# A change to a kernel

A Trainium2 kernel in raw Bass. Each change is traced through the code before it is run; then its result is given, and at the end why.

## The inputs

The reference program's inputs, by name, type and shape:

~~~text
x: float32 [4, 1024, 256]
ctx_768: float32 [4, 77, 192]
mask_BxS2_bk0: bool [4, 77]
g_xattn: float32 [2]
g_ffn: float32 [2]
L0_xattn_ln_x_g: float32 [192]
L0_xattn_ln_x_b: float32 [192]
L0_xattn_ln_l_g: float32 [256]
L0_xattn_ln_l_b: float32 [256]
L0_xattn_qn_g: float32 [64]
L0_xattn_kn_g: float32 [64]
L0_xattn_Wq: float32 [256, 256]
L0_xattn_Wkv: float32 [512, 192]
L0_xattn_Wlkv: float32 [512, 256]
L0_xattn_Wo: float32 [256, 256]
L0_xattn_bo: float32 [256]
L0_ffn_Wr: float32 [256, 64]
L0_ffn_br: float32 [64]
L0_ffn_Wup: float32 [64, 256, 64]
L0_ffn_bup: float32 [64, 64]
L0_ffn_Wgate: float32 [64, 256, 64]
L0_ffn_bgate: float32 [64, 64]
L0_ffn_Wdown: float32 [64, 64, 256]
L0_ffn_bdown: float32 [64, 256]
L1_xattn_Wq: float32 [256, 1024]
L1_xattn_Wk: float32 [192, 1024]
L1_xattn_Wv: float32 [192, 1024]
L1_xattn_Wo: float32 [1024, 256]
L1_xattn_bo: float32 [256]
L1_ffn_clip_x: float32 [1]
L1_ffn_clip_down: float32 [1]
L1_ffn_w_gate: float32 [704, 256]
L1_ffn_w_up: float32 [704, 256]
L1_ffn_w_down: float32 [256, 704]
~~~

## The kernel

This version passes the check below. Parts that the changes do not touch are left out, as marked.

~~~python
from contextlib import ExitStack
import concourse.bass as bass
from concourse import mybir
ALU = mybir.AluOpType
ACT = mybir.ActivationFunctionType
F32 = mybir.dt.float32
F16 = mybir.dt.float16
BF16 = mybir.dt.bfloat16
U32 = mybir.dt.uint32
U8 = mybir.dt.uint8
X = mybir.AxisListType.X
EPS = 1e-5
MAGIC = 12582912.0
NJ = 1232
WORDS = 53100
class Lane:
    def __init__(self, e, sems, name):
        self.e, self.sems, self.name, self.n, self.passed = e, sems, name, 0, {}
    def wait_ge(self, name, value):
        if value > self.passed.get(name, 0):
            self.e.wait_ge(self.sems[name], value)
            self.passed[name] = value
# ... lines 23 to 67 left out
def build(nc, I, out):
    ctx = ExitStack()
    with ctx:
        emit(nc, I, out, ctx)
def emit(nc, I, out, ctx):
    S = Counted(nc, ctx)
    ps = ctx.enter_context(nc.psum_tensor("ps", [128, 8, 512], F32))
    arena = ctx.enter_context(nc.sbuf_tensor("arena", [128, WORDS], F32))
    MQD = nc.dram_tensor("mq_scratch", [2, 2, 128, 4, NJ], F16).ap()
    VWD = nc.dram_tensor("vw_scratch", [2, 4, NJ, 256], F16).ap()
    FSD = nc.dram_tensor("share_scratch", [64, 8, 512], F32).ap()
    HSD = nc.dram_tensor("wide_scratch", [96, 128, 2, 512], F32).ap()
    xv = I["x"].rearrange("(i p) d -> p i d", p=128)
# ... lines 81 to 83 left out
    def bank(i, n=1):
        return ps[:, i, :] if n == 1 else ps[:, i:i + n, :].rearrange("p b n -> p (b n)")
    A = area(0, WORDS)
    xs, ident, ones, half = A.take([32, 256]), A.take([128]), A.take([128]), A.take([64])
# ... lines 88 to 90 left out
    L = area(BASE, WORDS)
# ... lines 92 to 128 left out
    R = area(SETS[0][0], SETS[0][1])
    WL, WC, WO = R.take([2, 768]), R.take([2, 512]), R.take([2, 256])
    U = area(SETS[1][0], SETS[1][1])
    WA, WB, TT = U.take([8, 256]), U.take([2, 1024]), U.take([8, 308])
    cT = U.take([2, 308])
    s0_ = U.at
    SM = [[U.take([4, 308], F16) for _ in range(2)] for _ in range(2)]
    U = area(s0_, SETS[1][1])
    SV = [[U.take([4, 256], F16) for _ in range(2)] for _ in range(2)]
    UF = [area(SETS[1][1] - 308 * (z + 1), SETS[1][1]).take([308]) for z in range(2)]
    assert s0_ + 4 * 616 <= SETS[1][1] - 616
    R = area(q0_, q0_ + 4096)
    RXT = [(XTh, XTl), [R.take([2, 512], F16) for _ in range(2)]]
    wr, WR = R.take([2, 64]), [R.take([2, 64], F16) for _ in range(2)]
    brB = R.take([64])
    lgt, ex = [[R.take([4, 64]) for _ in range(2)] for _ in range(2)]
    rsm = [R.take([12]) for _ in range(2)]
    T_ = area(TOP, WORDS)
    stg, SC, B1, B2 = T_.take([4096]), T_.take([2048]), T_.take([2048]), T_.take([2048])
    FS_at = T_.at
    SCt, SCt2 = [v.rearrange("p (j h e) -> p j h e", h=2, e=64) for v in (SC, T_.take([2048]))]
    M = area(BASE, TOP)
    UP, GT = [[M.take([2, 4096], F16) for _ in range(2)] for _ in range(2)]
    WD = [M.take([32, 256], F16) for _ in range(2)]
    SEL_at = M.at
    HS = [M.take([2, 512]) for _ in range(2)]
    MXT = [[M.take([2, 512], F16) for _ in range(2)] for _ in range(2)]
    mxh = M.take([4, 256])
    AFTER = M.at
    bup, bgt = M.take([32]), M.take([32])
    BD = [M.take([256], F16) for _ in range(2)]
    dup, low, up64 = M.take([128]), M.take([128]), M.take([64])
    io, msm, cq = M.take([64]), M.take([16]), M.take([4, 8])
    HS.append(M.take([2, 512]))
    bd = M.take([256])
    FSX = [M.arena[:, M.at - 256:M.at + 256]]
    assert M.at + 256 <= M.hi
    STG = [stg[:, 1024 * i:1024 * i + 1024] for i in range(4)]
    mg_, FR = stg[:, 2048:4096], stg[:, 0:2048]
    FS = area(FS_at, WORDS).take([4096], F16)
    W_ = area(TOP + 4096 + 1536, FS_at)
    HQ4 = [W_.take([512]) for _ in range(4)]
    FSX += [W_.take([512]) for _ in range(2)]
    Hh, Hl = [W_.take([512], F16) for _ in range(3)], [W_.take([512], F16) for _ in range(3)]
    MV = [area(TOP, TOP + 2464).take([2, 2, NJ], F16), area(TOP + 2464, TOP + 5024).take([2, 10, 256], F16)]
    L = area(BASE, TOP)
    MQ, VW = [MV[0]], [MV[1]]
    for b in range(1, 4):
        MQ.append(L.take([2, 2, NJ], F16))
        VW.append(L.take([2, 10, 256], F16))
    bo1B = L.take([256])
    LP = [L.take([NJ]) for _ in range(3)]
    PT = [[L.take([10, 128], F16) for _ in range(2)] for _ in range(3)]
    lsm = [L.take([48]) for _ in range(3)]
    H_end = BASE + 6 * 4096
    assert L.at <= H_end <= SEL_at
    Z = area(SEL_at, SEL_at + 2048)
    HQ_at = (Z.hi, Z.hi + 1536)
    assert Z.hi + 3072 <= AFTER
    K_ = area(TOP + 5024, WORDS)
    XH = [K_.take([4, 256]) for _ in range(6)] + [Z.take([4, 256]) for _ in range(2)]
    raw = area(TOP + 5024 + 2048, WORDS)
    wg, wu, wd = raw.take([6, 256]), raw.take([6, 256]), raw.take([2, 704])
    L = area(AFTER, TOP)
    WG, WU, WDq = L.take([2, 704], BF16), L.take([2, 704], BF16), L.take([6, 256], BF16)
    sw, s, am, rw = L.take([16]), L.take([24]), L.take([32]), L.take([16])
    H = area(BASE, H_end).take([6, 4096])
    L = area(TOP, TOP + 5024)
    XQ = [L.take([2, 512], BF16) for _ in range(2)]
    FSb = [L.take([512]) for _ in range(2)]
    Y2 = [L.take([4, 256]) for _ in range(2)]
    mg, nmg = L.take([1]), L.take([1])
    SD, dg = L.take([256]), L.take([128])
    hm, sgx = L.take([48]), L.take([12])
    HQ = [area(v, v + 1536).take([6, 512], BF16) for v in HQ_at]
    LAG = 7
    def pj_bank(tg, t):
        return 2 * (t % 2) if tg else 0
    def mx_bank(h, j):
        return 2 * ((9 * h + j) % 2) if h < 3 else 2
    def front(b):
        o = []
        for tg, (st, no, tu, pj, gap, rn, nr, tr) in enumerate(((-4, -1, 3, 7, 2.6, 16.8, (21, 22.5), (32, 34.8)),
                                                               (0, 8, 17, 24, 2, 32, (37, 39), (40, 43)))):
            o += [(st, "ST", b, tg), (no, "NO", b, tg), (tu, "TU", b, tg, 0), (tu + 1, "TU", b, tg, 1)]
            for t in range(4):
                p = pj + gap * t
                o += [(p, "PJ", b, tg, t), (p + 1.2, "EV", b, tg, t), (p + 1.5, "VH", b, tg, t)]
            o += [(rn, "RN", b, tg)]
            for w in range(2):
                o += [(nr[w], "NR", b, tg, w)] + [(tr[w] + 0.7 * h, "TR", b, tg, 4 * w + h) for h in range(4)]
        for h, (p, gap) in enumerate(((46, 1.05), (56, 1.05), (66, 1.05), (76, 1.3))):
            o += [(p - 2, "KM", b, h)] + [(p + gap * m, "MX", b, h, m) for m in range(9)]
            o += [(p + 8 * gap + 0.9, "NEG", b, h), (p + 8 * gap + 3, "QB", b, h)]
        return [(72 * (b - 1) + x[0] + 0.2,) + x[1:] for x in o]
    def setup():
        o = [(0.2, "WL"), (1, "C0"), (4.1, "C1"), (6, "C2")] + [(9 + 2 * b, "C3", b) for b in range(4)]
# ... lines 226 to 232 stand in the diff
        for t in range(72):
            n = 72 * b + t
            o += [(n, "SC", b, t), (n + 1.1, "LO", b, t), (n + LAG + 0.9, "GA", b, t)]
        for tg in range(2):
            p = 72 * b + 36 * tg + 35 + LAG + 1
            o += [(p + 1.6, "PA", b, tg, 0), (p + 3.6, "PB", b, tg, 0), (p + 5.6, "PA", b, tg, 1), (p + 7.6, "PB", b, tg, 1)]
        return o
    def routing():
        o = [(0, "RW")]
        for n in range(8):
            p = 216 + (2 + 6.5 * n if n < 6 else 54 if n == 6 else 90)
# ... lines 244 to 253 stand in the diff
    PLACED += routing()
    ORDER = [x[1:] for x in sorted(PLACED, key=lambda x: x[0])]
    def steps(n):
        b, t = divmod(n, 72)
        tg, r = divmod(t, 36)
        return (b, tg) + divmod(r, 9)
    WB_ = 16 * 18
    W1JOBS = []
    for c in range(4):
        for nm, D in (("Wup", UP), ("Wgate", GT)):
            for k in range(2):
                W1JOBS.append((I[nm][128 * k:128 * k + 128, 1024 * c:1024 * c + 1024],
                               D[0][:, k, 1024 * c:1024 * c + 1024], D[1][:, k, 1024 * c:1024 * c + 1024]))
    for c2 in range(8):
        W1JOBS.append((I["Wdown"][512 * c2:512 * c2 + 512, :].rearrange("(c p) d -> p c d", p=128),
                       WD[0][:, 4 * c2:4 * c2 + 4, :], WD[1][:, 4 * c2:4 * c2 + 4, :]))
    other, srt = B1, B2
    gv = other[:, 0:64].rearrange("p (q n) -> p q n", q=2)
    G = other[:, 64:192].rearrange("p (q n) -> p q n", q=2)
    thr, cm = other[:, 192:200], other[:, 256:768].rearrange("p (k n) -> p k n", k=8)
    kc = other[:, 768:768 + 88].rearrange("p (s k) -> p s k", k=8)
    ct, pas, cur = other[:, 880:888], other[:, 888:896], other[:, 896:897]
    t64 = [other[:, 1024 + 64 * i:1088 + 64 * i] for i in range(8)]
    gt_, eq_, tot, cum, rank, sel = [t[0:64] for t in t64[0:6]]
    sc_ = other[:, 900:932]
    GTB, EQ, CS = mg_, other, srt
    FD = [(CS, GTB)[q // 2][:, 1024 * (q % 2):1024 * (q % 2) + 1024].rearrange("p (i e) -> p i e", e=128) for q in range(4)]
    SL = ((0, 512), (512, 1024), (1024, NJ))
    PTL = PT
    def sorted_at(g):
        return (4 * (g % 2), g // 2) if g < 4 else (8 + 4 * (g // 2 - 2), g % 2)
    EARLY = 96
    HOIST, at = [("turn", 0), ("turn", 1)], 0
    def early_until(n):
        return [(("up", "gate")[i % 2], i // 2) for i in range(at, n)]
    for steps_, then in ([(80, [("turn", 2)]), (24, [])] + [(0 if i == 0 else 2, [("count", i)]) for i in range(11)]
                         + [(2, [("rank",)]), (7, [("above",)]), (3, [("tied",)]), (5, [("shares", 0), ("shares", 1)])]
                         + [(1, [("share", q)] + [("shares", q + 2)] * (q < 2)) for q in range(4)] + [(4, [("turn", 3)])]):
        HOIST += early_until(at + steps_) + then
        at += steps_
    assert at >= 130
    HOIST += early_until(2 * EARLY)
    UNITS = weave([(g, c, 0) for g in range(3, 8) for c in range(32)], [(g, c, 1) for g in range(3) for c in range(32)])
    NARROW = 2
    EXPERTS = []
    for n in range(256 + NARROW):
        if n < 256:
            g, c, early = UNITS[n]
            if not early:
                EXPERTS.append(("widen", n, 96 + 32 * (g - 3) + c))
                if g < 7 and c in (8, 12, 16):
                    EXPERTS.append(("norm", g + 1) if c == 8 else ("turn", g + 1, c // 4 - 3))
                if g == 7 and c in (8, 12, 16, 20):
                    EXPERTS.append(("stats1",) if c == 8 else ("norm", 8) if c == 12 else ("turn", 8, c // 4 - 4))
            else:
                EXPERTS.append(("reload", n, 32 * g + c))
        if n >= NARROW:
            EXPERTS.append(("narrow", n - NARROW))
    DONE = {}
    for n, (g, c, early) in enumerate(UNITS):
        if c == 31:
            DONE[g] = 2 * len(DONE)
    SIDE = [("begin", 0), ("begin", 1), ("begin", 2)]
    for src in range(2):
        SIDE += [("round", src, c) for c in (0, 2, 4)]
        SIDE += [("flip", src, k, c0) for k in range(2) for c0 in (0, 4)]
    SIDE += [("round", 2, 0)] + [("flipd", c) for c in (0, 2, 4)]
    NT = 32
    ATTEND, at = [], 0
    for i in range(NT + 4):
        g, t = divmod(i, 4)
        if i < NT:
            ATTEND.append(("sim", i))
        if g < 7 and t < 2:
            ATTEND.append((("stats", "norm")[t], g + 1))
        if i >= 8 and t in (0, 2, 3):
            ATTEND.append((("last_stats", None, "last_norm", "peak")[t], g - 2))
        if i >= 4 and at < len(SIDE):
            ATTEND.append(("side", SIDE[at]))
            at += 1
        if i >= 4:
            ATTEND.append(("gather", i - 4))
        if 2 <= i < NT + 2:
            ATTEND.append(("flip", i - 2))
        if i < NT:
            ATTEND.append(("scale", i))
        if 2 <= i < NT + 2:
            ATTEND.append(("rest", i - 2))
        if g < 7 and t in (1, 2):
            ATTEND.append(("turn", g + 1, t - 1))
        if i >= 4 and at < len(SIDE):
            ATTEND.append(("side", SIDE[at]))
            at += 1
    assert at == len(SIDE)
    ATTEND += [("last_stats", 7), ("last_norm", 7), ("peak", 7)]
    def tensor(e):
        W = Lane(e, S, "pe_own")
        empty = {b: [] for b in range(8)}
        def claim(*banks):
            for b in banks:
                for name, n in empty[b]:
                    W.wait_ge(name, n)
        def mm(o, l, r, start, stop):
            return e.matmul(o, l, r, start=start, stop=stop, skip_group_check=True)
        def mm3(o, L, R, start, stop):
            mm(o, L[0], R[0], start, False)
            mm(o, L[0], R[1], False, False)
            return mm(o, L[1], R[0], False, stop)
        def tp(o, i, idt):
            return e.transpose(o, i, idt)
        W.wait_ge("wA", 96)
        for k in range(2):
            mm(bank(0)[:, 0:512], rep(lb[:, k:k + 1], [128, 128]), WL[:, k, 0:512], k == 0, k == 1)
            m = mm(bank(1)[:, 0:256], rep(lb[:, k:k + 1], [128, 128]), WL[:, k, 512:768], k == 0, k == 1)
        m.then_inc(S["first"], 1)
        empty[0] = empty[1] = [("bias", 1)]
        W.wait_ge("const", 5)
        def C0():
            W.wait_ge("wB", WB_)
            for k, n in ((0, 128), (1, 64)):
                m = mm(bank(6), rep(cb[0:n, k:k + 1], [n, 128]), WC[0:n, k, :], k == 0, k == 1)
            m.then_inc(S["first"], 1)
            empty[6] = [("bias", 2)]
        def C2():
            for b in range(4):
                W.wait_ge("cxn", b + 1)
                tp(bank(4)[:, 77 * b:77 * b + 77], cx[0:77, b, 0:128], ident[0:77, 0:77])
                m = tp(bank(5)[0:64, 77 * b:77 * b + 77], cx[0:77, b, 128:192], ident[0:77, 0:77])
            m.then_inc(S["first"], 1)
            empty[4], empty[5] = [("cact", 1), ("ctl", 1)], [("cact", 2), ("ctl", 2)]
        def C3(b):
            bk = 6 + b % 2
            claim(bk)
            W.wait_ge("cact", 2)
            W.wait_ge("ctl", 2)
            W.wait_ge("wsplit", 2)
            for k, n in ((0, 128), (1, 64)):
                m = mm3(bank(bk)[0:77, :], (CTh[0:n, k, b, :], CTl[0:n, k, b, :]), (WCh[0:n, k, :], WCl[0:n, k, :]),
                        k == 0, k == 1)
            m.then_inc(S["first"], 1)
            empty[bk] = [("ckv", 2 * b + 2)]
        def C5(b):
            bk = 4 + b % 2
            claim(bk)
            W.wait_ge("kcn", b + 1)
            for h in range(4):
                m = tp(bank(bk)[:, 77 * h:77 * h + 77], KC[0:77, b, h, :], ident[0:77, 0:77])
            m.then_inc(S["first"], 1)
            empty[bk] = [("cact", 6 + b + 1), ("ctl", 2 + b + 1)]
        def PT(ph, c):
            bk = 4 + c % 4
            claim(bk)
            W.wait_ge("pw", 64 + 32 * ph)
            for k, n in ((0, 128), (1, 64)):
                m = mm(bank(bk)[:, 0:308], WB[0:n, k, 128 * c:128 * c + 128], cT[0:n, k, :], k == 0, k == 1)
            m.then_inc(S["t1"], 1)
            empty[bk] = [("t1e", 8 * ph + c + 1)]
        def PU(i):
            if i < 32:
                h = 4 * (i // 4 % 4) + i % 4
                o, c, dk, bk = 64 * (h % 2), h // 2, i // 16, 4 + i % 4
                claim(bk)
                W.wait_ge("t1e", 8)
                W.wait_ge("pa", 16)
                m = mm(bank(bk)[:, 0:308], WA[o:o + 64, c, 128 * dk:128 * dk + 128], TT[o:o + 64, c, :], True, True)
                m.then_inc(S["u"], 1)
                empty[bk] = [("ul", i // 2 + 1)] if i % 2 == 0 else [("uh", i + 1)]
        def PV(i):
            if i < 64:
                h = 4 * (i // 4 % 4) + i % 4
                o, c, b, bk = 64 * (h % 2), h // 2, i // 16, 4 + i % 4
                claim(bk)
                W.wait_ge("t1e", 16)
                W.wait_ge("pa", 32)
                m = mm(bank(bk)[0:77, 0:256], TT[o:o + 64, c, 77 * b:77 * b + 77], WA[o:o + 64, c, :], True, True)
                m.then_inc(S["u"], 1)
                empty[bk] = [("ul", 16 + i // 2 + 1)] if i % 2 == 0 else [("uh", 33 + i)]
        def turned(src, k, bk, n):
            claim(bk)
            for t in range(4):
                W.wait_ge("xn", 4 * n + t + 1)
                m = tp(bank(bk)[:, 128 * t:128 * t + 128], src[:, t, 128 * k:128 * k + 128], ident)
            m.then_inc(S["xT"], 1)
            empty[bk] = [("xTh", 2 * n + k + 1), ("xTl", 2 * n + k + 1)]
        def TU(b, tg, k):
            turned(xh, k, k, 2 * b + tg)
        def PJ(b, tg, t):
            g = 2 * b + tg
            bk = pj_bank(tg, t)
            claim(bk, bk + 1)
            W.wait_ge("xTh", 2 * g + 2)
            W.wait_ge("xTl", 2 * g + 2)
            W.wait_ge("wsplit", 1)
            for k in range(2):
                L_ = (XTh[:, k, 128 * t:128 * t + 128], XTl[:, k, 128 * t:128 * t + 128])
                mm3(bank(bk), L_, (WLh[:, k, 0:512], WLl[:, k, 0:512]), k == 0, k == 1)
                m = mm3(bank(bk + 1)[:, 0:256], L_, (WLh[:, k, 512:768], WLl[:, k, 512:768]), k == 0, k == 1)
            m.then_inc(S["pj"], 1)
            empty[bk] = empty[bk + 1] = [("qkv", 2 * (4 * g + t + 1))]
        def TR(b, tg, k):
            w, h = divmod(k, 4)
            g, bk = 2 * b + tg, k % 4
            claim(bk)
            W.wait_ge("nk2", 2 * g + w + 1)
            for t in range(4):
                m = tp(bank(bk)[:, 128 * t:128 * t + 128],
                       ND[:, t, 4 * (1 - w) + h, :], ident)
            m.then_inc(S["tr"], 1)
            empty[bk] = [("qa" if w else "ka", 4 * g + h + 1), ("ql" if w else "kb", 4 * g + h + 1)]
        def MXT_(b, h, j):
# ... lines 464 to 466 left out
            claim(bk, bk + 1)
# ... lines 468 to 480 left out
        def QBT(b, h):
            bk = 1 + 2 * (h % 2)
            r16 = bank(bk).bitcast(F16)
            claim(bk)
# ... lines 485 to 489 left out
        def SCO(b, t):
# ... lines 491 to 497 left out
            claim(bk)
# ... lines 499 to 506 left out
        def GA(b, t_):
# ... lines 508 to 513 left out
            if c == 0:
                claim(bk)
# ... lines 516 to 531 left out
        def PA(b, tg, j):
            g = 2 * b + tg
            claim(7)
# ... lines 535 to 540 left out
        def PB(b, tg, j):
            g = 2 * b + tg
            claim(7)
# ... lines 544 to 551 left out
        def RC(g):
            z = g % 2
            claim(2 + z)
# ... lines 555 to 563 left out
        def SPT(p):
            for q in range(2):
                claim(q)
# ... lines 567 to 571 left out
        do = {"C0": C0, "C2": C2, "C3": C3, "C5": C5, "PT": PT, "PU": PU, "PV": PV, "TU": TU, "PJ": PJ, "TR": TR, "MX": MXT_,
# ... lines 573 to 578 left out
        def wide(D, n, g, c, bk, done):
            X_ = MXT[g % 2]
            claim(bk)
# ... lines 582 to 596 left out
        def count(s_):
            T_ = 2 if s_ == 0 else 8
            claim(0, 1)
            W.wait_ge("ctr", s_ + 1)
            mm(bank(0)[0:64, 0:T_], ones[0:64, 0:64], ct[0:64, 0:T_], True, True).then_inc(S["cnt"], 1)
        def rank_equal():
            claim(2)
# ... lines 604 to 614 left out
        def shares(q):
            claim(q % 2)
# ... lines 617 to 622 left out
        def share(q):
            W.wait_ge("fD", q + 1)
            for h in range(2):
                bk = 2 + h
                claim(bk)
# ... lines 628 to 632 left out
        for q in range(4):
            bk = 4 + q
            claim(bk)
# ... lines 636 to 666 left out
        def narrow(n):
            g, c, after_ = UNITS[n]
            q, b0 = n % 3, 6 if after_ else 4
            if c == 0:
                claim(b0, b0 + 1)
# ... lines 672 to 678 left out
            W.wait_ge("hh", n + 1)
# ... lines 680 to 699 left out
        def sim(i):
# ... lines 701 to 705 left out
            for n, (n0, n1) in enumerate(SL):
                claim(n)
# ... lines 708 to 712 left out
        def gather1(j):
            b, T_ = j // 8, PTL[j % 3]
            claim(6)
            W.wait_ge("ph", 3 * j + 3)
# ... lines 717 to 723 left out
        def flip(j):
            W.wait_ge("pn", j + 1)
            for n, c0 in enumerate((0, 4, 8)):
                claim(3 + n)
# ... lines 728 to 731 left out
                empty[3 + n] = [("ph", 3 * j + n + 1), ("pl", 3 * j + n + 1)]
        def side(x):
            if x[0] == "flip":
                src, k, c0 = x[1:]
                claim(7)
# ... lines 737 to 743 left out
            elif x[0] == "flipd":
                claim(7)
# ... lines 746 to 764 left out
        def whole_max(n):
            claim(7)
# ... lines 767 to 771 left out
        def whole(g):
            W.wait_ge("xq", g + 1)
            for k in range(2):
                claim(6 + k)
# ... lines 776 to 782 left out
        for n in range(48):
# ... lines 784 to 786 left out
            for bk, D in ((n % 3, WG), (3 + n % 3, WU)):
                claim(bk)
# ... lines 789 to 795 left out
        claim(7)
# ... lines 797 to 799 left out
        for g in range(8):
            b0 = 2 * (g % 3)
            claim(b0, b0 + 1)
# ... lines 803 to 811 left out
    def vector(e):
        W = Lane(e, S, "dve_own")
# ... lines 814 to 823 left out
        def stats(g, done="var", folded=False):
            for i in range(4 * g, 4 * g + 4):
                m = e.bn_stats(st6[:, i % 4, :], xs[:, i, :])
# ... lines 827 to 836 left out
        def normed(dst, g, done="xn"):
            for i in range(4 * g, 4 * g + 4):
                ts(dst[:, i % 4, :], xs[:, i, :], mv[:, i, 0:1], rst[:, i:i + 1], ALU.subtract,
# ... lines 840 to 843 left out
        def WLT():
# ... lines 845 to 847 left out
            for k in range(2):
                m = ts(WL[:, k, :], WL[:, k, :], lg[:, k:k + 1], None, ALU.mult)
            W.after(W.own(m))
            for k in range(2):
                m = cp(WLh[:, k, :], WL[:, k, :])
            W.after(W.own(m))
            for k in range(2):
                m = tt(WLl[:, k, :], WL[:, k, :], WLh[:, k, :], ALU.subtract)
            m.then_inc(S["wsplit"], 1)
        def C0():
# ... lines 858 to 874 left out
        def C1():
# ... lines 876 to 894 left out
        def C2():
# ... lines 896 to 899 left out
        def C3(b):
# ... lines 901 to 911 left out
        def C4():
# ... lines 913 to 923 left out
        def C5(b):
# ... lines 925 to 927 left out
        def PU(i):
# ... lines 929 to 933 left out
            tt(SM[z][1][:, :, c0:c0 + 77], bank(4 + u % 4)[:, 0:308].rearrange("p (b j) -> p b j", b=4),
               SM[z][0][:, :, c0:c0 + 77], ALU.subtract).then_inc(S["ul"], 1)
        def PV(i):
# ... lines 937 to 941 left out
            tt(SV[z][1][0:77, u % 4, :], bank(4 + u % 4)[0:77, 0:256], SV[z][0][0:77, u % 4, :],
               ALU.subtract).then_inc(S["ul"], 1)
        def ST(b, tg):
            g = 2 * b + tg
            W.wait_ge("xin%d" % b, 16)
# ... lines 947 to 967 left out
        def RN(b, tg):
# ... lines 969 to 971 left out
            if tg == 0 and b < 2:
                KA, KB, QA, QB, V = SETS[b][2]
                W.wait_ge("wsplit", 2)
                if b == 1:
                    W.wait_ge("ulp", 48)
# ... lines 977 to 1037 left out
        def PB(b, tg, j):
            g = 2 * b + tg
            i = 4 * g + 2 * j
            y = xs[:, i:i + 2, :]
# ... lines 1042 to 1066 left out
        def RD_(g):
            z = g % 2
            W.wait_ge("rex", g + 1)
            W.after(W.own(red(rsm[z][:, 4:8], ex[z], ALU.add)))
            W.after(W.own(e.reciprocal(rsm[z][:, 8:12], rsm[z][:, 4:8])))
            j, h = sorted_at(g)
            tt(SCt[:, j:j + 4, h, :], ex[z], rep(rsm[z][:, 8:12].unsqueeze(2), [128, 4, 64]), ALU.mult).then_inc(S["rsc"], 1)
# ... lines 1074 to 1086 left out
        def SX(p, lv, k):
# ... lines 1088 to 1095 left out
        do = {"WL": WLT, "C0": C0, "C1": C1, "C2": C2, "C3": C3, "C4": C4, "C5": C5, "PU": PU, "PV": PV, "ST": ST, "NO": NO, "TU": TU, "EV": EV,
              "RN": RN, "NR": NR, "TR": TR, "KM": KMT, "MX": MXT_, "NEG": NEG, "GA": GA, "PA": PA, "PB": PB, "RW": RW, "RA": RA,
              "RB": RB, "RT": RT, "RC": RC, "RD": RD_, "SX": SX}
# ... lines 1099 to 1123 left out
        for n, (lv, k) in enumerate([(lv, k) for lv in range(10) for k in range(lv + 1)]):
            if n >= SORT_EARLY:
                SX(0, lv, k)
        for lv in range(10):
            if lv == 4:
                group_norm(2)
            for k in range(lv + 1):
                SX(1, lv, k)
# ... lines 1132 to 1228 left out
        def low_half(n):
            W.wait_ge("hh", n + 1)
            tt(Hl[n % 3], HQ4[n % 4], Hh[n % 3], ALU.subtract).then_inc(S["hl"], 1)
        def residual(n):
# ... lines 1233 to 1237 left out
            for u in range(2):
                y = xs[:, 4 * g + 2 * u:4 * g + 2 * u + 2, :]
# ... lines 1240 to 1295 left out
        for x in ATTEND:
# ... lines 1297 to 1325 left out
            elif x[0] == "gather":
                j = x[1]
                y = xs[:, j, :]
# ... lines 1329 to 1335 left out
            elif x[0] == "rest":
                j = x[1]
                for n, (r_, u0, c0, c1) in enumerate(((128, 0, 0, 4), (128, 0, 4, 8), (128, 0, 8, 9), (80, 1, 9, 10))):
                    bk = min(n, 2)
                    W.wait_ge("ph", 3 * j + bk + 1)
                    m = tt(PT[j % 3][1][0:r_, c0:c1, :],
                           bank(3 + bk)[0:r_, 128 * u0:128 * (u0 + c1 - c0)].rearrange("p (c t) -> p c t", t=128),
                           PT[j % 3][0][0:r_, c0:c1, :], ALU.subtract)
# ... lines 1344 to 1392 left out
        def finish(g):
# ... lines 1394 to 1399 left out
            if g == 7:
                v = xs[:, 28:32, :]
# ... lines 1402 to 1413 left out
    def scalar(e):
        W = Lane(e, S, "act_own")
# ... lines 1416 to 1420 left out
        def load(name, dst, src):
            e.dma_start(dst, src).then_inc(S[name], 16)
        load("gate", gat[:, 0:2], I["g_xattn"].partition_broadcast(128))
        load("gate", gat[:, 2:4], I["g_ffn"].partition_broadcast(128))
        load("wB", cx[0:77], I["ctx"].rearrange("b j c -> j b c"))
        for k in range(2):
            n = 128 - 64 * k
            load("wB", WC[0:n, k, :], I["WkvT"][128 * k:128 * k + n, :])
            load("wB", cb[0:n, k:k + 1], I["ln_x_b"][128 * k:128 * k + n].unsqueeze(1))
            load("wB", cg[0:n, k:k + 1], I["ln_x_g"][128 * k:128 * k + n].unsqueeze(1))
        W.wait_ge("gate", 32)
        fn(gat[:, 4:8], gat[:, 0:4], ACT.Tanh).then_inc(S["gates"], 1)
        def C2():
# ... lines 1434 to 1436 left out
        def C3(b):
# ... lines 1438 to 1440 left out
        def C5(b):
            W.wait_ge("first", 7 + b + 1)
            e.copy(KAc[:, b], bank(4 + b % 2)[:, 0:308].rearrange("p (h j) -> p h j", h=4)).then_inc(S["cact"], 1)
        def PT(ph, c):
            W.wait_ge("t1", 8 * ph + c + 1)
            e.activation(TT[:, c, :], bank(4 + c % 4)[:, 0:308], ACT.Copy, scale=1.0 if ph else 0.125).then_inc(S["t1e"], 1)
        def PU(i):
# ... lines 1448 to 1452 left out
            W.wait_ge("st%d" % z, 32 * (u // 8))
            m = e.copy(SM[z][0][:, :, c0:c0 + 77], bank(4 + u % 4)[:, 0:308].rearrange("p (b j) -> p b j", b=4))
            if u % 2:
                W.wait_ge("ulp", u // 2 - 1)
                m = e.copy(UF[u // 2 % 2], bank(4 + u % 4)[:, 0:308])
            m.then_inc(S["uh"], 1)
        def PV(i):
# ... lines 1460 to 1466 left out
            W.wait_ge("st%d" % z, 128 + 32 * (u // 8))
            m = e.copy(SV[z][0][0:77, u % 4, :], bank(4 + u % 4)[0:77, 0:256])
            if u % 2:
                W.wait_ge("ulp", 16 + u // 2 - 1)
# ... lines 1471 to 1479 left out
        def VH(b, tg, t):
# ... lines 1481 to 1484 left out
            if b == 1 and i == 0:
                W.wait_ge("ul", 48)
                W.wait_ge("ulp", 48)
# ... lines 1488 to 1524 left out
        def RC(g):
            W.wait_ge("rls", 2 * g + 2)
            fn(ex[g % 2], lgt[g % 2], ACT.Exp).then_inc(S["rex"], 1)
# ... lines 1528 to 1531 left out
        do = {"C2": C2, "C3": C3, "C5": C5, "PT": PT, "PU": PU, "PV": PV, "TU": TU, "EV": EV, "VH": VH, "NR": NR, "TR": TR, "QB": QBT, "SC": SCO,
# ... lines 1533 to 1540 left out
        def weight(n):
            src, hi, lo = W1JOBS[n]
            z = (n + 1) % 4
            st = STG[z] if len(src.shape) == 2 else STG[z].rearrange("p (c d) -> p c d", c=4)
            W.wait_ge("g%d" % z, 16 * (n // 4 + 1))
            e.copy(hi, st).then_inc(S["wh"], 1)
# ... lines 1547 to 1586 left out
        def high_half(n):
            W.wait_ge("nar", n - 2)
            W.wait_ge("hf", 2 * n + 2)
            e.copy(Hh[n % 3], HQ4[n % 4]).then_inc(S["hh"], 1)
# ... lines 1591 to 1623 left out
        for x in ATTEND:
# ... lines 1625 to 1634 left out
            elif x[0] == "flip":
                j = x[1]
                W.wait_ge("av", j - 2)
                for n, (r_, u0, c0, c1) in enumerate(((128, 0, 0, 4), (128, 0, 4, 8), (128, 0, 8, 9), (80, 1, 9, 10))):
# ... lines 1639 to 1642 left out
                    if n != 2:
                        m.then_inc(S["ph"], 1)
# ... lines 1645 to 1676 left out
    def gpsimd(e):
        W = Lane(e, S, "pool_own")
# ... lines 1679 to 1688 left out
        def C0():
            W.wait_ge("css", 1)
            power(crs[0:77], 4, "const")
        def C4():
            W.wait_ge("css", 6)
            power(css[0:77].rearrange("p b h -> p (b h)"), 16, "const")
        def PU(i):
# ... lines 1696 to 1700 left out
            e.tensor_tensor(SM[z][1][:, :, c0:c0 + 77], UF[u // 2 % 2].rearrange("p (b j) -> p b j", b=4),
                            SM[z][0][:, :, c0:c0 + 77], ALU.subtract).then_inc(S["ulp"], 1)
        def PV(i):
# ... lines 1704 to 1708 left out
            e.tensor_tensor(SV[z][1][0:77, u % 4, :], UF[u // 2 % 2][0:77, 0:256], SV[z][0][0:77, u % 4, :],
                            ALU.subtract).then_inc(S["ulp"], 1)
# ... lines 1711 to 1715 left out
            V = SETS[b % 2][2][4]
            i, n = 4 * tg + t, 8 * b + 4 * tg + t + 1
            W.wait_ge("vh", n)
            e.tensor_tensor(V[1][:, i, :, 0:64], V32[t % 2], V[0][:, i, :, 0:64], ALU.subtract).then_inc(S["vl"], 1)
        def RN(b, tg):
            W.wait_ge("ssv", 2 * b + tg + 1)
            power(SS[tg].rearrange("p i h -> p (i h)"), 32, "rn")
        def LO(b, t):
            n = 72 * b + t
            nk_ = 128 if steps(n)[3] < 8 else 77
            W.wait_ge("p", n + 1)
            e.tensor_tensor(PL[n % 8][0:nk_], P[n % 5][0:nk_], PH[n % 8][0:nk_], ALU.subtract).then_inc(S["lo"], 1)
        def RA(g):
            W.wait_ge("var", 8 + g + 1)
            power(rst[:, 4 * g:4 * g + 4], 4, "rstd")
        def RD_(g):
            j, h = sorted_at(g)
            W.wait_ge("rsc", g + 1)
            e.tensor_copy(SCt2[:, 4 * (g % 4):4 * (g % 4) + 4, g // 4, :], SCt[:, j:j + 4, h, :]).then_inc(S["rsc2"], 1)
        do = {"C0": C0, "C4": C4, "PU": PU, "PV": PV, "ST": ST, "VH": VH, "RN": RN, "LO": LO, "RA": RA, "RD": RD_}
        for x in ORDER:
            if x[0] in do:
                do[x[0]](*x[1:])
        W.wait_ge("rsc", 8)
        W.after(W.own(e.memset(up64[0:64], 1.0)))
        e.affine_select(out=up64[0:64], in_=up64[0:64], compare_op=ALU.is_gt, fill=0.0, base=0, pattern=[[1, 64]],
                        channel_multiplier=-1).then_inc(S["const"], 1)
        e.iota(io[0:64], [[1, 64]], base=0, channel_multiplier=0, allow_small_or_imprecise_dtypes=True).then_inc(S["const"], 1)
        for n, (src, hi, lo) in enumerate(W1JOBS):
            z = (n + 1) % 4
            st = STG[z] if len(src.shape) == 2 else STG[z].rearrange("p (c d) -> p c d", c=4)
            W.wait_ge("wh", n + 1)
            e.tensor_tensor(lo, st, hi, ALU.subtract).then_inc(S["wl"], 1)
        def rstd(g, n, var, done):
            W.wait_ge(var, n + 1)
            power(rst[:, 4 * g:4 * g + 4], 4, done)
        rstd(0, 16, "var", "rstd")
        for x in ATTEND:
            if x[0] == "side" and x[1] == ("begin", 0):
                W.wait_ge("my", 16)
                e.memset(sw, 1.0).then_inc(S["const"], 1)
            elif x[0] == "stats":
                rstd(x[1], 16 + x[1], "var", "rstd")
            elif x[0] == "last_stats":
                rstd(x[1], x[1], "fvar", "frstd")
            elif x[0] == "gather":
                j = x[1]
                y = xs[:, j, :]
                W.wait_ge("y1", j + 1)
                e.tensor_tensor(y, y, bo1B, ALU.add).then_inc(S["x2"], 1)
            elif x[0] == "scale":
                i = x[1]
                p3 = LP[i % 3].rearrange("p (h j) -> p h j", h=16)
                W.wait_ge("rc", i + 1)
                e.tensor_tensor(p3, p3, rep(lsm[i % 3][:, 32:48].unsqueeze(2), [128, 16, 77]), ALU.mult).then_inc(S["pn"], 1)
        W.wait_ge("y1", 32)
        e.memset(mg, MAGIC).then_inc(S["const"], 1)
        e.memset(nmg, -MAGIC).then_inc(S["const"], 1)
        e.memset(hm, 0.0).then_inc(S["const"], 1)
        for g in range(7):
            v = xs[:, 4 * g:4 * g + 4, :]
            W.wait_ge("y2", g + 1)
            e.tensor_tensor(v, v, Y2[g % 2], ALU.add).then_inc(S["fo"], 1)
    def sync(e):
        W = Lane(e, S, "sp_own")
        def load(name, dst, src):
            e.dma_start(dst, src).then_inc(S[name], 16)
        load("wA", WL[:, :, 0:256], I["WqT"].rearrange("(k p) n -> p k n", p=128))
        load("wA", WL[:, :, 256:768], I["WlkvT"].rearrange("(k p) n -> p k n", p=128))
        for k in range(2):
            load("wA", lg[:, k:k + 1], I["ln_l_g"][128 * k:128 * k + 128].unsqueeze(1))
            load("wA", lb[:, k:k + 1], I["ln_l_b"][128 * k:128 * k + 128].unsqueeze(1))
        load("xin0", xs[:, 0:8, :], xv[:, 0:8, :])
        load("wB", WO, I["WoT"].rearrange("(k p) n -> p k n", p=128))
        load("wB", boB, I["bo0"].partition_broadcast(128))
        load("wB", mu, I["mask"].rearrange("b j -> (b j)").partition_broadcast(128))
        for b in range(4):
            load("wB", mcu[0:77, b:b + 1], I["mask"][b].unsqueeze(1))
        for k in range(2):
            load("wB", g2[64 * k:64 * k + 64, :], I["qn_g"].unsqueeze(1))
# ... lines 1796 to 1825 stand in the diff
        load("w1", brB, I["br"].partition_broadcast(128))
        W.wait_ge("rsc", 8)
        W.wait_ge("rsc2", 8)
        for k in range(2):
            load("w1", bd[64 * k:64 * k + 64, :], I["bdown"])
        load("w1", bup, I["bup"])
        load("w1", bgt, I["bgate"])
        for n, (src, hi, lo) in enumerate(W1JOBS):
            z = (n + 1) % 4
            st = STG[z] if len(src.shape) == 2 else STG[z].rearrange("p (c d) -> p c d", c=4)
            W.wait_ge("wl", n - 3)
            load("g%d" % z, st, src)
        W.wait_ge("routed", 1)
        load("swap", B2[0:64], B1[64:128])
        load("swap", B2[64:128], B1[0:64])
        W.wait_ge("routed", 2)
        load("swap", G[0:64, :, 0:32], gv[64:128])
        W.wait_ge("routed", 4)
        load("swap", msm[64:128, 12:14], msm[0:64, 12:14])
        def load1(b):
            for n in range(2):
                for k in range(2):
                    load("op%d" % b, MQ[b][:, n, k, :], MQD[n, k, :, b, :])
                load("op%d" % b, VW[b][:, n, 0:9, :], VWD[n, b, 0:1152, :].rearrange("(c p) d -> p c d", p=128))
                load("op%d" % b, VW[b][0:80, n, 9, :], VWD[n, b, 1152:1232, :])
        for n in range(8):
            q, h = divmod(n, 2)
            W.wait_ge("fsc", n + 1)
            load("fsd", FSD[:, 4 * h + q, :], FR[64 * h:64 * h + 64, 512 * q:512 * q + 512])
        W.wait_ge("fsd", 128)
        late = [n for n in range(256) if UNITS[n][2]]
        def reload(j):
            z = j % 3
            W.wait_ge("hs%d" % z, 16 * 32)
            if j >= 3:
                W.wait_ge("hf", 2 * late[j - 3] + 1)
            load("hr%d" % z, HS[z], HSD[j])
        at = 0
        for n, (g, c, _) in enumerate(UNITS):
            if n >= 3:
                W.wait_ge("hf", 2 * (n - 3) + 2)
            for u in range(2):
                load("fb%d" % (n % 3), FSX[n % 3][64 * u:64 * u + 64], FSD[2 * c + u, g, :].partition_broadcast(64))
            while at < EARLY and late[at] <= n + 4:
                reload(at)
                at += 1
            if n == 10:
                W.wait_ge("fl", 8)
                W.wait_ge("st0", 384)
                W.wait_ge("st1", 384)
                load1(0)
        W.wait_ge("my", 16)
        load("w2", bo1B, I["bo1"].partition_broadcast(128))
        for dst, nm in ((wg, "wgate"), (wu, "wup")):
            load("w2", dst[:, 0:5, :], I[nm][0:640, :].rearrange("(c p) d -> p c d", p=128))
            load("w2", dst[0:64, 5, :], I[nm][640:704, :])
        load("w2", wd, I["wdown"].rearrange("(k p) i -> p k i", p=128))
        load("w2", s[:, 0:1], I["clip_x"].partition_broadcast(128))
        load("w2", s[:, 1:2], I["clip_down"].partition_broadcast(128))
        for b in range(1, 4):
            load1(b)
        for g in range(8):
            if g < 7:
                W.wait_ge("fo", g + 1)
            else:
                W.wait_ge("y2", 9)
            load("out", ov[:, 4 * g:4 * g + 4, :], xs[:, 4 * g:4 * g + 4, :])
        W.wait_ge("out", 128)
    block = ctx.enter_context(nc.Block())
    @block.sync
    def _(e):
        sync(e)
    @block.tensor
    def _(e):
        tensor(e)
    @block.vector
    def _(e):
        vector(e)
    @block.scalar
    def _(e):
# ... lines 1906 to 1909 left out
def kernel(**inputs):
# ... lines 1911 to 1916 left out
    A = {
# ... lines 1918 to 1932 left out
        "Wq1T": lay(n["L1_xattn_Wq"].T), "Wk1": lay(n["L1_xattn_Wk"]), "Wv1": lay(n["L1_xattn_Wv"]),
        "Wo1": lay(n["L1_xattn_Wo"]), "bo1": lay(n["L1_xattn_bo"]),
# ... lines 1935 to 1938 left out
    arrays, I = {}, {}
    for k, a in A.items():
        arrays["in_" + k] = a
        I[k] = nc.dram_tensor("in_" + k, a.shape, mybir.dt.from_np(a.dtype), kind="ExternalInput").ap()
    o = nc.dram_tensor("out", (4096, 256), F32, kind="ExternalOutput").ap()
    build(nc, I, o)
    r = run_bass_kernel_spmd(nc, [arrays], core_ids=[0])
    return r.results[0]["out"].reshape(4, 1024, 256)
~~~

## The check

Each version is built for the chip and then run in the instruction-level simulator with its race detector on. The run must end, and the outputs must be finite and agree with the reference within bounds. A version can fail by a data race, a semaphore race, a deadlock, NaN or inf, wrong values, a read of memory that it has not written, or a refusal by the build. The simulator fills memory that was never written with NaN and refuses most reads of bytes that still belong to an earlier tile.

## Change 1, to the kernel above

~~~diff
--- before.py
+++ after.py
@@ -226,7 +226,7 @@
         o += [(18, "C4")] + [(20 + b, "C5", b) for b in range(4)]
         u = [("PT", 0, c) for c in range(8)] + [("PU", i) for i in range(34)]
         u += [("PT", 1, c) for c in range(8)] + [("PV", i) for i in range(66)]
-        o += [(12 + 64 * n / len(u),) + x for n, x in enumerate(u)]
+        o += [(5 + 71 * n / len(u),) + x for n, x in enumerate(u)]
         return [(x[0] - 77 + 0.3,) + x[1:] for x in o]
     def back(b):
         o = []
@@ -244,10 +244,11 @@
             o += [(p, "RA", n), (p + 2.5, "RB", n), (p + 4, "RT", n, 0), (p + 4.5, "RT", n, 1), (p + 6, "RC", n), (p + 8, "RD", n)]
         o += [(216 + 32, "SP", 0)]
         ex = [(lv, k) for lv in range(10) for k in range(lv + 1)]
-        o += [(216 + 33.5 + 1.5 * n, "SX", 0) + x for n, x in enumerate(ex[:SORT_EARLY])]
+        o += [(216 + 33.5 + 1.5 * n, "SX", 0) + x for n, x in enumerate(ex[:28])]
+        o += [(216 + 86 + 0.8 * n, "SX", 0) + x for n, x in enumerate(ex[28:SORT_EARLY])]
         o[0] = (215.5, "RW")
         return [(x[0] + 0.4,) + x[1:] for x in o]
-    SORT_EARLY = 28
+    SORT_EARLY = 40
     PLACED = setup()
     for b in range(4):
         PLACED += front(b) + back(b)
@@ -1796,30 +1797,32 @@
             load("wB", kg[64 * k:64 * k + 64, :], I["kn_g"].unsqueeze(1))
         for k, n in ((0, 128), (1, 64)):
             load("pw", cT[0:n, k, :], I["ctxT"][128 * k:128 * k + n, :])
-        for ph, (na, nb) in enumerate((("Wq1T", "Wk1"), ("Wo1", "Wv1"))):
-            if ph:
-                W.wait_ge("t1", 8)
+        def factors(ph):
             for k, n in ((0, 128), (1, 64)):
-                load("pw", WB[0:n, k, :], I[nb][128 * k:128 * k + n, :])
-            if ph:
+                load("pw", WB[0:n, k, :], I[("Wk1", "Wv1")[ph]][128 * k:128 * k + n, :])
+        def factor(ph):
+            load("pa", WA, I[("Wq1T", "Wo1")[ph]].rearrange("(c p) d -> p c d", p=128))
+        factors(0)
+        factor(0)
+        for b in range(1, 4):
+            load("xin%d" % b, xs[:, 8 * b:8 * b + 8, :], xv[:, 8 * b:8 * b + 8, :])
+        W.wait_ge("t1", 8)
+        factors(1)
+        for j in range(8):
+            z, dk, hh = j % 2, j // 4, j % 4
+            if j == 7:
                 W.wait_ge("u", 32)
-            load("pa", WA, I[na].rearrange("(c p) d -> p c d", p=128))
-            if ph == 0:
-                for b in range(1, 4):
-                    load("xin%d" % b, xs[:, 8 * b:8 * b + 8, :], xv[:, 8 * b:8 * b + 8, :])
-                for j in range(8):
-                    z, dk, hh = j % 2, j // 4, j % 4
-                    W.wait_ge("ul", 2 * j + 2)
-                    W.wait_ge("ulp", 2 * j + 2)
-                    for n in range(2):
-                        load("st%d" % z, MQD[n, dk, :, :, 308 * hh:308 * hh + 308], SM[z][n])
-            else:
-                for j in range(16):
-                    z, b, q = j % 2, j // 4, j % 4
-                    W.wait_ge("ul", 16 + 2 * j + 2)
-                    W.wait_ge("ulp", 16 + 2 * j + 2)
-                    for n in range(2):
-                        load("st%d" % z, VWD[n, b, 308 * q:308 * q + 308, :].rearrange("(h j) d -> j h d", j=77), SV[z][n][0:77])
+                factor(1)
+            W.wait_ge("ul", 2 * j + 2)
+            W.wait_ge("ulp", 2 * j + 2)
+            for n in range(2):
+                load("st%d" % z, MQD[n, dk, :, :, 308 * hh:308 * hh + 308], SM[z][n])
+        for j in range(16):
+            z, b, q = j % 2, j // 4, j % 4
+            W.wait_ge("ul", 16 + 2 * j + 2)
+            W.wait_ge("ulp", 16 + 2 * j + 2)
+            for n in range(2):
+                load("st%d" % z, VWD[n, b, 308 * q:308 * q + 308, :].rearrange("(h j) d -> j h d", j=77), SV[z][n][0:77])
         W.wait_ge("tr", 64)
         for k in range(2):
             load("w1", wr[:, k, :], I["Wr"][128 * k:128 * k + 128, :])
~~~

### Trace

1. Hunks in order.
   - Hunk 1, `setup`: the `u` list (PT, PU, PV) moves from `12 + 64 * n / len(u)` to `5 + 71 * n / len(u)`. This changes its interleaving with C2, C3, C4 and C5 on every engine that walks `ORDER`. Touched: PSUM banks 4 to 7, TT, WA, WB, SM, SV, and semaphores t1, t1e, u, ul, uh, first, cact, ctl, ckv.
   - Hunk 2, `routing`: SX items 0 to 27 keep their times, and items 28 to 39 go at 216 + 86 + 0.8n. `SORT_EARLY` becomes 40. Touched: the vector order and the sort buffers.
   - Hunk 3, `sync`: the two-phase loop is unrolled. WB phase 1 loads right after `t1` 8, WA phase 1 loads at j == 7 behind `u` 32, and the stores keep their waits. Touched: pw, pa, xin1 to xin3, st0, st1, MQD, VWD.

2. Hunk 1, the new order. len(u) = 8 + 34 + 8 + 66 = 116, and the step is 71/116 = 0.612. PT(0,0) is at 5.00, PT(0,1) at 5.61, PT(0,2) at 6.22, PT(0,4) at 7.45, PT(0,6) at 8.67, PT(0,7) at 9.28, PU(0) at 9.90. The fixed items are WL at 0.2, C0 at 1, C1 at 4.1, C2 at 6, C3 at 9, 11, 13 and 15, C4 at 18, and C5 at 20 to 23. All shift by the same -76.7. Before the change PT(0,0) stood at 12, after C2. Now the tensor queue runs C0, PT(0,0), PT(0,1), C2, PT(0,2) and onward.

3. Banks in that stretch. PT uses `bk = 4 + c % 4`: PT(0,0) writes bank 4, columns 0 to 307, and PT(0,1) writes bank 5. Each calls `claim(bk)`, finds `empty` still `[]`, and waits only on `W.wait_ge("pw", 64)`. Each sets `empty[bk] = [("t1e", 8 * ph + c + 1)]`, so bank 4 is owed t1e 1 and bank 5 is owed t1e 2. ScalarE's reader is `W.wait_ge("t1", 8 * ph + c + 1)` followed by the activation from `bank(4 + c % 4)[:, 0:308]`.

4. Does C2 honour those debts? The printed tensor C2 is `W.wait_ge("cxn", b + 1)`, then `tp(bank(4)[:, 77 * b:77 * b + 77], ...)` and `tp(bank(5)[0:64, ...], ...)`. It contains no `claim`. It then replaces the entries with `empty[4], empty[5] = [("cact", 1), ("ctl", 1)], ...`, so the t1e 1 and t1e 2 debts are never waited on here. When C2 was the first user of banks 4 and 5, nothing was owed; now something is.

5. Could `cxn` imply the ScalarE reads? The increment of cxn lies in lines left out, so the printed side is followed instead. ScalarE's `do` holds no C0 or C1. Its first `ORDER` items are PT(0,0) and PT(0,1), each printed as one wait on t1 and one increment of t1e. For cxn to cover the reads, its producer would have to be ordered after them, by a wait on t1e or in some other way. The printed t1e waits are the tensor ones in PU, PV and the claims; nothing printed links the context normalisation to t1e, and its inputs are the `ctx` load and the statistics. PE itself has waited on no t1e value before C2. The accesses are therefore ScalarE reading bank 4 columns 0 to 307 on 128 partitions, and PE writing bank 4 columns 0 to 76, 77 to 153, and so on, on the same partitions. No edge leads from the read to the write.

6. Does PE program order rescue it? It orders PT(0,0)'s matmul before C2's transpose, not the other engine's read. The Trainium skill's PSUM page says a PE write and a ScalarE access to one bank and 32-partition quadrant at the same time raise a collision, unarbitrated by the hardware, and that guarding is by bank. With cxn already at 1, the transpose into bank 4 follows PT(0,1) by little more than a matmul's length, while ScalarE is just reading bank 4. If the write wins, TT[:, 0] also gets context values. Bank 5 repeats this with PT(0,1). This is an unordered write after read.

7. Deadlock in the new order? PT(0,2) claims bank 6 for bias 2, owed by the vector engine's earlier C1. PT(0,4) claims bank 4 for cact 1 and ctl 1, which C2's consumers give. ScalarE walks the same order: PT(0,0), PT(0,1), C2, PT(0,2). C3(0) on bank 6 waits t1e 7 from PT(0,6), which precedes it at 8.67 < 9. PT(0,7) at 9.28 uses bank 7 and owes t1e 8; C3(1) at 11 claims it. No circular wait appears. The count of `first` stays 1, 2, 3 for bias, C0 and C2, then 4 to 7 for C3 and 8 to 11 for C5, agreeing with `W.wait_ge("first", 7 + b + 1)`.

8. Hunk 3, WB overwritten early: could a phase 0 PT still read it? `W.wait_ge("t1", 8)` stands before `factors(1)`, and t1 reaches 8 only from the last matmul of the eighth PT. pw reads 64 + 32 = 96 for phase 1, the full total of six loads. That closes it.

9. Hunk 3, WA overwritten at j == 7: are PU's reads over? `W.wait_ge("u", 32)` precedes `factor(1)`, and PU issues exactly 32 matmuls that increment u. Can u reach 32 before store j = 7? PU(28) to PU(31) fill SM z = 1 and ScalarE needs `st1` at 32 * (u // 8) = 96 for them, that is, stores j = 1, 3 and 5, all issued earlier. No cycle. PV waits `pa` 32, met by the second WA load.

10. Hunk 3, phase 1 stores: j = 0 waits ul 18, j = 15 waits ul 48, as before, and st0 and st1 total 8 * 32 + 4 * 32 = 384 each, matching `W.wait_ge("st0", 384)`. TT rewritten by PT(1,c): the t1 value follows PU's matmuls in PE order, and matmuls complete in program order. Closed.

11. Hunk 2: item 27 stands at 33.5 + 40.5 = 74, item 28 at 86 and item 39 at 94.8, so SX order stays ascending. The later loop skips `n < SORT_EARLY`, so items 40 to 54 run there and none runs twice. SX's body is partly left out; its buffers are those the first 28 already use. Nothing printed contradicts it.

12. Weighing. The store reordering and the sort shift hold up on the printed lines. The fault is in hunk 1: C2 has no claim, and banks 4 and 5 now carry PT results awaiting ScalarE when C2 transposes into them. The missing edge is there on every schedule and occurs near the start of the kernel, ahead of any value check. The forecast is a data race on PSUM bank 4, PE's C2 transpose against ScalarE's PT read, then the same on bank 5.

Verdict before the run: it fails with a data race (chance of passing: 5 in 100).

### Result

The version failed with a data race.

~~~text
PsumBankConflict: PSUM bank conflict (core 0): PE WRITE(ps) and the earlier Activation READ(ps) both use PSUM bank 4, partitions 0-31, and nothing orders them: the earlier instruction is Activation instruction #11 and engine PE is only synchronized with Activation instructions through #10.
Prior Instruction I-24628 : ACT Activation wait:S[t1]>=1 out=[dt.float32@arena_set+36619:[[53100, 128], [1, 308]]] in=[dt.float32@ps_set+2048:[[4096, 128], [1, 308]], 0, 0.125, 0] func=ActivationFunctionType.Copy  update:S[t1e]++1
Current Instruction I-1199 :  PE Matmult wait:S[cxn]>=1 out=[dt.float32@ps_set+2048:[[4096, 128], [1, 77]]] in=[dt.float32@arena_set+8192:[[53100, 77], [1, 77]], dt.float32@arena_set+23747:[[53100, 77], [1, 128]]] start_tensor_calc=True stop_tensor_calc=True is_transpose=True tile_size=(128, 128) tile_position=(0, 0) 
~~~

## Trying a fix

Steps 3 to 6 found it. The message's bank 4 (offset 2048 = 4 * 512) is read by PT(0,0), 308 columns after `S[t1]>=1`; C2's 77-column transpose waits only for `S[cxn]>=1`. C2 must collect t1e 1 and, for bank 5, t1e 2 before writing.

~~~diff
--- before.py
+++ after.py
@@ -377,4 +377,5 @@
             empty[6] = [("bias", 2)]
         def C2():
+            claim(4, 5)
             for b in range(4):
                 W.wait_ge("cxn", b + 1)
~~~

`claim(4, 5)` makes PE wait for t1e 1 and 2, so both ScalarE reads end before the transposes. ScalarE reaches PT(0,0) and PT(0,1) before its own C2 and needs only t1 there, so no circular wait arises, and no count changes. C0 stays the first user of bank 6. The remaining risk is a hidden fault in left-out lines, such as scratch shared by C3 and PU, or the longer early run of SX. Chance of passing: 83 in 100.

The patched version deadlocked.

~~~text
DeadlockException: Deadlock detected!
simulate(): machine quiescent with 30 timeline(s) still parked — deadlock:
  core 0 I-1359: parked on SemWait { wait: SyncWait { sync_type: semaphore, id: 109, ant_name: Some("ul"), wait_mode: sem_ge_imm, wait_value: Some(9), wait_reg: None }, receive_overhead_ns: 12 }
  core 0 I-19080: parked on SemWait { wait: SyncWait { sync_type: semaphore, id: 152, ant_name: Some("cact"), wait_mode: sem_ge_imm, wait_value: Some(7), wait_reg: None }, receive_overhead_ns: 7 }
  core 0 I-19082: parked on DeviceAcquire { device: Engine { engine: DVE, component: WAIT_STAGE }, role: OTHER, parts: DeviceParts { mask: 65535, mode: 0 } }
  core 0 I-19084: parked on DeviceAcquire { device: Engine { engine: DVE, component: WAIT_STAGE }, role: OTHER, parts: DeviceParts { mask: 65535, mode: 0 } }
[cut]
~~~

### A second try, on top of the first

The first fault is gone and a deadlock it hid shows, in the printed part of a cut message. `ul` 9 is the debt of PU(16), `i // 2 + 1`, on bank 4; `cact` 7 is the ScalarE copy of C5(0). Hunk 1 puts PU(16), n = 24, at 19.69 and C5(0) stays at 20, so PE's C5(0) claims bank 4 while VectorE's read of PU(16), likely two items later at PU(18), stands behind VectorE's C5(0). That waits for ScalarE, which waits for PE. Bank 5 repeats it: C5(1) at 21 falls before PU(19), and C5(3) at 23 falls just behind PU(21) at 22.75. A repair has to place every C5 after PU(19) at 21.53 and before PU(20) at 22.14, where both banks are drained.

~~~diff
--- before.py
+++ after.py
@@ -224,5 +224,5 @@
     def setup():
         o = [(0.2, "WL"), (1, "C0"), (4.1, "C1"), (6, "C2")] + [(9 + 2 * b, "C3", b) for b in range(4)]
-        o += [(18, "C4")] + [(20 + b, "C5", b) for b in range(4)]
+        o += [(18, "C4")] + [(21.55 + 0.04 * b, "C5", b) for b in range(4)]
         u = [("PT", 0, c) for c in range(8)] + [("PU", i) for i in range(34)]
         u += [("PT", 1, c) for c in range(8)] + [("PV", i) for i in range(66)]
~~~

C5(0) to C5(3) now stand at 21.55 to 21.67, behind PU(18) and PU(19), so the readers of PU(16) and PU(17) precede them in every queue. C5(2) and C5(3) claim only what C5(0) and C5(1) owe, which carries no lag. RN(0,0) still comes later, and no count changes. The lag of two is inferred from the lengths 34 and 32. The longer early SX run and left-out buffers remain the risk. Chance of passing: 80 in 100.

The patched version passed the check.

The passing run confirms both mends together, though not on a chip. `claim(4, 5)` cures the bank race, and moving C5 cures the deadlock. PE gives up running C2 ahead of ScalarE's two reads. C5(0) and C5(1) move 1.55 and 0.59 later in placement units, and C5(2) and C5(3) move 0.37 and 1.33 earlier. RN(0,0) stands at 21.7 on this scale, so "still comes later" holds only for C5(0) and C5(1): the other two stood behind it before. The second cause says a repair "has to place every C5" before PU(20); by the same reasoning other gaps would serve, such as between PU(23) at 23.97 and PU(24) at 24.59. The lag of two is a guess at left-out lines, and it does not fit ScalarE. C3(3) at 15 claims bank 7 for `uh` 8, owed by PU(7) at 14.18. With a ScalarE lag of two that copy would stand at PU(9), 15.41, behind ScalarE's own C3(3), which presumably waits for PE. Yet PE got past C3(3) in both tries, so ScalarE's lag is probably at most one. The copy of PU(17) then stands no later than PU(18) at 20.91, before C5(1) at 21, so "Bank 5 repeats it" is not borne out for C5(1).

## Why change 1 failed

The deciding rule is the PSUM page's: two engines on one bank and quadrant need an ordering. Before the change PT started at 12, so C2 was the first user of banks 4 and 5, and the PTs that followed claimed what C2 owed. The page says the hardware does not arbitrate, so a run on the chip can go wrong too.

The second fault follows another rule: in queues that walk one order, a claim can be met only if the instruction that pays the debt stands before the claiming step, or does not wait on it, either directly or through the items ahead of it in its own queue. Before the change the step was 64 / 116 = 0.552. PU(4) on bank 4 stood at 18.62 and PU(5) on bank 5 at 19.17, while PU(6) and PU(7) followed at 19.72 and 20.28. Even with a reader two items behind, C5(0) at 20 and C5(1) at 21 met drained banks.

The trace in hindsight. The forecast was right. Step 4 decided it; step 6 tied it to the bank rule. Step 5 leaned on left-out lines: the producer of `cxn`, and "ScalarE's `do` holds no C0 or C1", whose dict is only partly printed. The result shows that neither orders this pair.

Step 7's "No circular wait appears" stops at C3(1) and is false for the whole list: the first try's run deadlocked at C5(0). It did not ask how far behind PU its readers run. The 34 PU entries for 32 matmuls hint at that lag.

To carry over. When placement times move one user of a PSUM bank ahead of another, check that the later user claims the bank or is ordered after the earlier readers in some other way, because a step written as first user may carry no wait. Recheck too that each claim's releasing copy comes earlier in the shared order, or that nothing ahead of it in its own queue waits on the claiming step.
